# A change to a kernel

A Trainium2 kernel in raw Bass. Each change is traced through the code before it is run; then its result is given, and at the end why.

## The inputs

The reference program's inputs, by name, type and shape:

~~~text
x: float32 [1, 2048, 256]
ctx_1024: float32 [1, 1601, 256]
mask_1x1xSxS2_ff0: float32 [1, 1, 2048, 1601]
mask_BxS2_bk0: bool [1, 1601]
L0_attn_Wq: float32 [256, 256]
L0_attn_Wk: float32 [256, 256]
L0_attn_Wv: float32 [256, 256]
L0_attn_Wo: float32 [256, 256]
L0_attn_rel: float32 [16, 129]
L0_attn_ln_gamma: float32 [256]
L0_attn_ln_beta: float32 [256]
L0_xattn_wq: float32 [256, 256]
L0_xattn_bq: float32 [256]
L0_xattn_wk: float32 [256, 256]
L0_xattn_bk: float32 [256]
L0_xattn_wv: float32 [256, 256]
L0_xattn_bv: float32 [256]
L0_xattn_wo: float32 [256, 256]
L0_xattn_bo: float32 [256]
L0_ffn_w_gate: float32 [768, 256]
L0_ffn_w_up: float32 [768, 256]
L0_ffn_w_down: float32 [256, 768]
L1_attn_w_qkv: float32 [256, 768]
L1_attn_b_qkv: float32 [768]
L1_attn_w_out: float32 [256, 256]
L1_attn_b_out: float32 [256]
L1_xattn_Wq: float32 [256, 256]
L1_xattn_bq: float32 [256]
L1_xattn_Wkv: float32 [512, 256]
L1_xattn_bkv: float32 [512]
L1_xattn_qn_w: float32 [16]
L1_xattn_qn_b: float32 [16]
L1_xattn_kn_w: float32 [16]
L1_xattn_kn_b: float32 [16]
L1_xattn_Wo: float32 [256, 256]
L1_xattn_bo: float32 [256]
L1_ffn_Wg: float32 [256, 8]
L1_ffn_W1: float32 [8, 256, 1024]
L1_ffn_W2: float32 [8, 1024, 256]
~~~

## The kernel

This version passes the check below. Parts that the changes do not touch are left out, as marked.

~~~python
from contextlib import ExitStack
import concourse.bass as bass
from concourse import mybir
from concourse.alu_op_type import AluOpType as ALU
FP32 = mybir.dt.float32
BF16 = mybir.dt.bfloat16
INT32 = mybir.dt.int32
UINT8 = mybir.dt.uint8
ACT = mybir.ActivationFunctionType
AX = mybir.AxisListType
P = 128
T = 2048
D = 256
FT = D // P
NT = T // P
TC = 1601
CT = -(-TC // P)
H = 16
DH = D // H
BANK = 512
CHUNK = 1024
PARTS = 3
# ... lines 23 to 27 left out
def cols_of(n, size=BANK):
    return [(c, min(c + size, n)) for c in range(0, n, size)]
class Mem:
# ... lines 31 to 41 left out
    def sb(self, name, shape, dtype=FP32):
        return self.stack.enter_context(self.nc.sbuf_tensor(f"{self.tag}_{name}", shape, dtype))
    def ps(self, name, shape, dtype=FP32):
        return self.stack.enter_context(self.nc.psum_tensor(f"{self.tag}_{name}", shape, dtype))
    def sem(self, name):
        self.sems.append(self.nc.alloc_semaphore(f"{self.tag}_{name}"))
# ... lines 48 to 51 left out
        ps = [m.ps(f"ps{b}", [P, BANK]) for b in range(2)]
# ... lines 53 to 75 left out
def project_split(nc, tag, jobs, v_job, scan=None):
    R = 4
    with ExitStack() as st:
        m = Mem(nc, st, tag)
        ps = [m.ps(f"ps{b}", [P, BANK]) for b in range(R)]
        pv = [m.ps(f"pv{b}", [P, BANK]) for b in range(2)]
        whole = [m.sb(f"whole{b}", [P, BANK]) for b in range(2)]
        rest = [m.sb(f"rest{b}", [P, BANK]) for b in range(R)]
        parts = [m.sb(f"parts{b}", [P, PARTS, BANK], BF16) for b in range(R)]
# ... lines 85 to 109 left out
        with nc.Block() as block:
# ... lines 111 to 125 left out
            def _(act):
# ... lines 127 to 131 left out
                for n, (j, f, lo, hi) in enumerate(work):
                    w = hi - lo
                    if j[0] is None:
                        src = j[1][:, f, lo:hi]
                    else:
                        act.wait_ge(done, n + 1)
                        src = ps[n % R][:, 0:w]
# ... lines 139 to 150 left out
            def _(dve):
# ... lines 152 to 156 left out
                for n, (j, f, lo, hi) in enumerate(work):
# ... lines 158 to 162 left out
                    dve.tensor_tensor(rest[n % R][:, 0:w], whole[n % 2][:, 0:w],
                                      parts[n % R][:, 0, 0:w], ALU.subtract).then_inc(resid, 1)
# ... lines 165 to 174 left out
            def _(pool):
                for n, (j, f, lo, hi) in enumerate(work):
                    w = hi - lo
                    pool.wait_ge(second, n + 1)
                    pool.tensor_tensor(parts[n % R][:, 2, 0:w], rest[n % R][:, 0:w],
                                       parts[n % R][:, 1, 0:w], ALU.subtract).then_inc(third, 1)
            @block.sync
            def _(sp):
                for n, (j, f, lo, hi) in enumerate(work):
                    sp.wait_ge(third, n + 1)
                    for t in range(PARTS):
                        at = PARTS - 1 - t if j[6] else t
                        sp.dma_start(j[5][f * P:(f + 1) * P, at, lo:hi],
                                     parts[n % R][:, t, 0:hi - lo]).then_inc(stored[n % R], 16)
# ... lines 189 to 195 stand in the diff
    rows_e = rows_m + PARTS
    loads = 8 + (mode == "rel")
    def rows_of(kt):
        return min(P, nk - kt * P)
# ... lines 200 to 255 stand in the diff
    for k in range(H):
        START.append(START[-1] + sum(map(is_slot, plan(k))))
# ... lines 258 to 263 stand in the diff
        k = h - 1 if isinstance(h, int) else 4
        slots = [e for e in plan(k) if is_slot(e)]
        return start_of(h - 1) + max(n for n, e in enumerate(slots) if e[:2] == ("unit", 1)) + 1
    def out_turned(h):
        k = h + 1 if isinstance(h, int) else 4
        slots = [e for e in plan(k) if is_slot(e)]
        return start_of(h + 1) + slots.index(("out", 1)) + 1
    with ExitStack() as st:
        m = Mem(nc, st, tag)
        q_exp = [m.sb(f"q_exp{b}", [P, T], BF16) for b in range(2)]
# ... lines 274 to 280 stand in the diff
        max_neg = m.sb("max_neg", [P, NT])
        max_rest = m.sb("max_rest", [P, NT])
        max_bf = m.sb("max_bf", [P, P], BF16)
        max_row = m.sb("max_row", [PARTS * NT, P], BF16)
# ... lines 285 to 292 stand in the diff
        max_in = [m.sem(f"max_in{b}") for b in range(2)]
        row_in = [m.sem(f"row_in{b}") for b in range(2)]
        consts = m.sem("consts")
        key_in = m.sem("key_in")
        v_set = m.sem("v_set")
        passed = m.sem("passed")
        v_tail = m.sem("v_tail")
        v_in = m.sem("v_in")
        scored = m.sem("scored")
        expd = m.sem("expd")
        pv_done = m.sem("pv_done")
        filled = m.sem("filled")
        emptied = m.sem("emptied")
        neg_done = m.sem("neg_done")
        cut = m.sem("cut")
# ... lines 308 to 314 stand in the diff
        def per_head(body):
            def program(eng, looped=H // 2 - 1):
                for h in (0, 1):
                    body(eng, h, 0, h)
                with eng.Fori(1, looped) as pair:
                    for b in range(2):
                        body(eng, 2 * pair + b, pair, b)
# ... lines 322 to 329 stand in the diff
                def operands(q, k, sem, h):
                    for dst, src, order in ((q, q_dram, (0, 1, 0)), (k, k_dram, (1, 2, 2))):
                        head = src[bass.ds(h * DH, DH), :, :]
                        sp.dma_start(dst[0:3 * DH, :], head.rearrange("d t n -> (d t) n")).then_inc(sem, 16)
                        for n, t in enumerate(order):
                            sp.dma_start(dst[(3 + n) * DH:(4 + n) * DH, :], head[:, t, :]).then_inc(sem, 16)
                def load_exp(h, b):
# ... lines 337 to 349 stand in the diff
                        sp.dma_start(q_exp[b][rows_m + t:rows_m + t + 1, :].rearrange("o (i q) -> o i q", i=NT),
                                     max_row[t * NT:(t + 1) * NT, :]).then_inc(row_in[b], 16)
                if mode == "row":
                    sp.wait_ge(consts, n_consts)
                    for k in k_max + k_exp:
                        sp.dma_start(k[PAIRS:PAIRS + 1, :], key_row).then_inc(key_in, 16)
# ... lines 356 to 360 left out
                def body(sp, h, pair, b):
# ... lines 362 to 365 left out
                    if k + 3 < H:
                        load_max(h + 3, 1 - b)
                per_head(body)(sp, H // 2 - 2)
            @block.tensor
            def _(pe):
# ... lines 371 to 479 stand in the diff
                        everything(False)
# ... lines 481 to 483 left out
                    everything(False)
# ... lines 485 to 508 stand in the diff
            @block.vector
            def _(dve):
                dve.memset(max_part[:, :, :], -3.0e38).then_inc(consts, 1)
                for k in k_exp:
                    dve.memset(k[PAIRS:rows_e, :], 1.0).then_inc(consts, 1)
# ... lines 514 to 527 stand in the diff
                        dve.tensor_reduce(max_neg[:, :], max_part[:, :, :], op=ALU.max, axis=AX.X,
                                          negate=True).then_inc(neg_done, 1)
                def keep_row(h, pair, b, slot, bank):
                    dve.wait_ge(filled, slot + 1)
                    if pair is not None:
                        dve.wait_ge(row_in[b], 16 * PARTS * (pair + 1))
                    dve.tensor_copy(max_row[:, :], bank[0:PARTS * NT, 0:P // 2].bitcast(BF16))\
                        .then_inc(row_sb, 1)
                    dve.wait_ge(row_sb, h + 1)
                    dve.sem_inc(emptied, 1)
                def normalise(h, slot, bank):
                    dve.wait_ge(filled, slot + 1)
                    turned_o = bank[:, :].rearrange("q (i c) -> q i c", i=NT)
                    dve.reciprocal(denom[:, :], turned_o[:, :, DH]).then_inc(denoms, 1)
                    dve.wait_ge(denoms, h + 1)
                    dve.tensor_tensor(o_tok[:, :, bass.ds(h * DH, DH)], turned_o[:, :, 0:DH],
                                      denom[:, :].unsqueeze(2).broadcast_to([P, NT, DH]),
# ... lines 545 to 566 stand in the diff
                    pool.memset(v_head[b][:, :, :], 0.0).then_inc(v_set, 1)
                pool.wait_ge(v_set, 2)
                for b in range(2):
                    pool.memset(v_head[b][:, :, DH:DH + 1], 1.0).then_inc(v_set, 1)
# ... lines 571 to 577 stand in the diff
                        pool.tensor_copy(v_head[b][0:nk - full * P, full, 0:DH],
                                         v_sb[0:nk - full * P, full, bass.ds(h * DH, DH)]).then_inc(v_tail, 1)
                        pool.wait_ge(v_tail, h + 1)
                        pool.sem_inc(passed, 1)
                    pool.tensor_copy(v_head[b][:, 0:full, 0:DH],
                                     v_sb[:, 0:full, bass.ds(h * DH, DH)]).then_inc(v_in, 1)
                def split_max(h):
                    pool.wait_ge(neg_done, h + 1)
                    at_least(pool, row_sb, h)
                    pool.sem_inc(passed, 1)
                    pool.tensor_copy(max_bf[:, 0:NT], max_neg[:, :]).then_inc(cut, 1)
                    pool.wait_ge(cut, 4 * h + 1)
                    pool.tensor_tensor(max_rest[:, :], max_neg[:, :], max_bf[:, 0:NT],
                                       ALU.subtract).then_inc(cut, 1)
                    pool.wait_ge(cut, 4 * h + 2)
                    pool.sem_inc(passed, 1)
                    pool.tensor_copy(max_bf[:, NT:2 * NT], max_rest[:, :]).then_inc(cut, 1)
                    pool.wait_ge(cut, 4 * h + 3)
                    pool.tensor_tensor(max_bf[:, 2 * NT:3 * NT], max_rest[:, :], max_bf[:, NT:2 * NT],
                                       ALU.subtract).then_inc(cut, 1)
# ... lines 598 to 604 left out
def project_norm(nc, tag, x_tok, src_fm=None, w=None, bias=None, ones=None, resid=1.0, eps=LN_EPS,
                 out=None, addend=None):
    out = x_tok if out is None else out
    KF = 0 if src_fm is None else src_fm.shape[1]
    with ExitStack() as st:
        m = Mem(nc, st, tag)
        ps = [m.ps(f"ps{b}", [P, BANK]) for b in range(2)] if KF else None
# ... lines 612 to 624 left out
        with nc.Block() as block:
            if KF:
                @block.tensor
                def _(pe):
                    for t in range(NT):
                        if t >= 2:
                            pe.wait_ge(summed, t - 1)
                        for k in range(KF):
                            last = pe.matmul(ps[t % 2][:, 0:D], src_fm[:, k, t * P:(t + 1) * P], w[:, k, :],
                                             start=k == 0, stop=k == KF - 1 and bias is None)
                        if bias is not None:
                            last = pe.matmul(ps[t % 2][:, 0:D], ones[0:1, :], bias[0:1, :],
# ... lines 637 to 639 left out
            def _(dve):
                src = y if KF or addend is not None else x_tok
# ... lines 642 to 671 left out
        lin, cen, sq, dev, inv = ([m.sb(f"{n}{b}", [P, BANK]) for b in range(2)]
                                  for n in ("lin", "cen", "sq", "dev", "inv"))
# ... lines 674 to 754 left out
        ps = [m.ps(f"ps{b}", [P, BANK]) for b in range(2)]
# ... lines 756 to 760 left out
        through = [sum(g[0] <= n for g in groups) for n in range(len(jobs))]
# ... lines 762 to 803 left out
def quantised_ffn(nc, tag, x_tok, x_fm, wg, wu, gate, magic_cell):
    X, G, U, HID, O = range(5)
# ... lines 806 to 816 left out
        ps = [m.ps(f"ps{b}", [P, BANK]) for b in range(4)]
# ... lines 818 to 956 left out
E = 8
# ... lines 958 to 964 left out
        ps, cum, tot = (m.ps(n, [P, BANK])[:, 0:NT * E].rearrange("p (t e) -> p t e", t=NT)
                        for n in ("logits", "cum", "tot"))
# ... lines 967 to 980 left out
        row = m.sb("row", [P, NT])
# ... lines 982 to 984 left out
        expd = m.sem("expd")
# ... lines 986 to 1014 left out
                def then(ins):
                    n[0] += 1
                    ins.then_inc(step, 1)
                    dve.wait_ge(step, n[0])
# ... lines 1019 to 1052 left out
def experts(nc, tag, x_tok, slot, back, gate_keep, w1, w2, rows_dram, res_dram, zero_done, addend, ident):
    with ExitStack() as st:
# ... lines 1055 to 1071 left out
        def at_least(eng, sem, value):
            if not (isinstance(value, int) and value <= 0):
                eng.wait_ge(sem, value)
# ... lines 1075 to 1082 left out
        with nc.Block() as block:
# ... lines 1084 to 1117 left out
            def _(pe):
                def body(pe, e, pair, b):
                    pe.wait_ge(x_in[b], 16 * (pair + 1))
                    at_least(pe, copied, e)
                    for k in range(FT):
                        for t in range(CAPT):
                            last = pe.transpose(pt[:, k, t * P:(t + 1) * P], xin[b][:, t, k * P:(k + 1) * P],
# ... lines 1125 to 1128 left out
                    for f in range(HET):
                        at_least(pe, gelued, e * HET + f - 3)
                        for k in range(FT):
                            last = pe.matmul(ph[f % 4][:, :], w1s[b][:, k, f * P:(f + 1) * P], xfm[b][:, k, :],
# ... lines 1133 to 1135 left out
                    for t in range(CAPT):
                        at_least(pe, kept, e * CAPT + t - 1)
                        for f in range(HET):
                            last = pe.matmul(pr[t][:, :], hid[b][:, f, t * P:(t + 1) * P], w2s[b][:, f, :],
# ... lines 1140 to 1167 left out
def load(nc, tag, pairs):
    with ExitStack() as st:
        done = Mem(nc, st, tag).sem("done")
        with nc.Block() as block:
            @block.sync
            def _(sp):
                for dst, src in pairs:
                    sp.dma_start(dst, src, allow_slow_non_contiguous=True).then_inc(done, 16)
                sp.wait_ge(done, 16 * len(pairs))
def begin_load(nc, triples):
    with nc.Block() as block:
        @block.sync
        def _(sp):
            for dst, src, sem in triples:
                sp.dma_start(dst, src, allow_slow_non_contiguous=True).then_inc(sem, 16)
# ... lines 1183 to 1190 left out
    return v.rearrange("(f p) -> p f", p=P)
def row_everywhere(v):
# ... lines 1193 to 1206 stand in the diff
            def _(sp):
# ... lines 1208 to 1215 stand in the diff
                def then(ins):
                    n[0] += 1
                    ins.then_inc(step, 1)
                    dve.wait_ge(step, n[0])
                dve.wait_ge(got, 32)
                then(dve.memset(lin[:, 0, 0:P - 1], NEG))
                then(dve.tensor_scalar(lin[:, 0, P - 1:2 * P - 1], r[:, 0, 0:MAXREL], r[:, 0, MAXREL:MAXREL + 1],
                                       None, ALU.subtract))
                then(dve.memset(lin[:, 0, 2 * P - 1:W], 0.0))
                then(dve.memset(lin[:, 1, 0:P], 0.0))
# ... lines 1226 to 1236 stand in the diff
    with ExitStack() as st:
        m = Mem(nc, st, tag)
        own, every = m.sb("own", [P, 1]), m.sb("every", [P, 1])
        reduced, spread, set_ = m.sem("reduced"), m.sem("spread"), m.sem("set")
        with nc.Block() as block:
            @block.vector
            def _(dve):
                dve.tensor_reduce(own[:, :], largest[:, :], op=ALU.max, axis=AX.X).then_inc(reduced, 1)
                dve.wait_ge(spread, 1)
                dve.tensor_scalar(flag[:, :], every[0:1, :], 0.0, None, ALU.is_gt).then_inc(set_, 1)
# ... lines 1247 to 1259 left out
def decoder(nc, a, out, stop=99, dump=None):
    Mem.retired.clear()
    with ExitStack() as top:
# ... lines 1263 to 1270 left out
        eye, neg_eye, group_mean = (c32[:, n, :] for n in range(3))
        eye_bf, flip = c16[:, 0, :], c16[:, 1, :]
        bands = c16[:, 2:4, :]
        before, ones_sq = c16[:, 4, :], c16[:, 5, :]
# ... lines 1275 to 1286 stand in the diff
            load(nc, "l0", [(x_tok[:, :, :], x_rows),
                            (c32[:, :, :], a["const32"].rearrange("c p n -> p c n")),
                            (wide16[:, :, :], a["const16"].rearrange("c p n -> p c n"))])
            prepare(nc, "p1", [lambda d: d.tensor_copy(c16[:, :, :], wide16[:, :, :])])
        prepare(nc, "p0", [lambda d: d.memset(ones[:, :], 1.0),
# ... lines 1292 to 1298 stand in the diff
                m = Mem(nc, st, tag)
                fm = m.sb("fm", [P, FT, T])
# ... lines 1301 to 1317 left out
        with ExitStack() as st:
            m = Mem(nc, st, "a0")
            v_sb = m.sb("v_sb", [P, NT, D])
            with ExitStack() as inner:
# ... lines 1322 to 1330 left out
                project_norm(nc, "a0n", x_tok, out=o_tok)
                to_feature_major(nc, "a0t", o_tok, fm, eye, gamma, beta)
# ... lines 1333 to 1339 stand in the diff
            mask_in = [m.sem(f"mask_in{n}") for n in range(4)]
            mask_rows = a["mask_1x1xSxS2_ff0"][0, 0].rearrange("(t p) n -> p t n", p=P)
            v_sb = m.sb("v_sb", [P, CT, D])
            flag = m.sb("flag", [1, 1], INT32)
            largest = m.sb("largest", [P, NT])
            with ExitStack() as inner:
# ... lines 1346 to 1363 left out
                project_split(nc, "x0s", [(w[0], fm, T, 0.25, cols[0], q_dram, False),
                                          (w[1], ctx, TC, 1.0, cols[1], kx_dram, True)], (w[2], ctx, TC, vb, v_sb),
# ... lines 1366 to 1372 stand in the diff
            gate = m.sb("gate", [P, F0T, T])
# ... lines 1374 to 1393 left out
        with ExitStack() as st:
# ... lines 1395 to 1410 left out
            attention(nc, "a1a", T, "tri", q_dram, k_dram, v_sb, o_tok, eye, flip=flip, bands=bands,
                      ident_bf=eye_bf)
        with ExitStack() as st:
            m = Mem(nc, st, "x1")
            v_sb = m.sb("v_sb", [P, CT, D])
            key_row = m.sb("key_row", [1, TC], BF16)
# ... lines 1417 to 1450 left out
            slot, back = m.sb("slot", [P, NT], mybir.dt.uint32), m.sb("back", [P, NT], mybir.dt.uint32)
# ... lines 1452 to 1511 left out
~~~

## The check

Each version is built for the chip and then run in the instruction-level simulator with its race detector on. The run must end, and the outputs must be finite and agree with the reference within bounds. A version can fail by a data race, a semaphore race, a deadlock, NaN or inf, wrong values, a read of memory that it has not written, or a refusal by the build. The simulator fills memory that was never written with NaN and refuses most reads of bytes that still belong to an earlier tile. The race detector takes semaphore waits and drains, with what follows from them, as order. Queue order serves between TensorE's matmuls and transposes, except in the row-tile case below; on another engine it does not order a compute instruction's write after an earlier compute instruction's read, whatever the distance. It also counts as data races, when nothing orders them, two engines on one PSUM bank and 32-partition quadrant, reads included; two matmuls from different row tiles of one tiling mode into one bank and quadrant; and two Pool instructions in which different Q7 cores both read or both write the same 16 partitions, the cores being counted from each operand's start partition. A wait on an engine's compute instruction covers its earlier compute instructions. Most reads of SBUF or PSUM bytes last written under another tensor's name are refused, padding included.

## Change 1, to the kernel above

~~~diff
--- before.py
+++ after.py
@@ -189,7 +189,8 @@
                 for b in range(R):
                     sp.wait_ge(stored[b], 16 * PARTS * len(work[b::R]))
 def attention(nc, tag, nk, mode, q_dram, k_dram, v_sb, o_tok, ident, flip=None, bands=None,
-              band_dram=None, key_row=None, mask_sb=None, mask_flag=None, neg_eye=None, ident_bf=None):
+              band_dram=None, band_rows=None, key_row=None, mask_sb=None, mask_flag=None, neg_eye=None,
+              ident_bf=None, group=2):
     causal = mode in ("rel", "tri")
     KT = -(-nk // P)
     rows_m = PAIRS + (mode == "row")
@@ -200,56 +201,66 @@
     def first_q(kt):
         return kt * P if causal else 0
     def chunks(kt):
-        return [(max(lo, first_q(kt)), hi) for lo, hi in cols_of(T, CHUNK) if hi > first_q(kt)]
+        return [(max(lo, first_q(kt)), hi) for lo, hi in cols_of(T) if hi > first_q(kt)]
     STEPS = [(kt, c) for kt in range(KT) for c in chunks(kt)]
     NC = len(STEPS)
     FIRST_OF = [min(n for n, s in enumerate(STEPS) if s[0] == kt) for kt in range(KT)] + [NC]
-    UNITS = [(i, c, lo, hi) for i in range(NT)
-             for c, (lo, hi) in enumerate(cols_of((i + 1) * P if causal else nk))]
+    GROUPS = [list(range(kt, min(kt + group, KT))) for kt in range(0, KT, group)]
+    NG = len(GROUPS)
+    def key_pieces(i):
+        n = (i + 1) * P
+        return [(max(hi - BANK, 0), hi) for hi in range(n, 0, -BANK)]
+    UNITS = []
+    if causal:
+        UNITS = [("keys", i, c, lo, hi) for i in range(NT) for c, (lo, hi) in enumerate(key_pieces(i))]
+    else:
+        whole, rest = nk // BANK, nk % BANK
+        at_once = BANK // rest
+        for i0 in range(0, NT, at_once):
+            tiles = range(i0, min(i0 + at_once, NT))
+            UNITS += [("keys", i, c, c * BANK, (c + 1) * BANK) for i in tiles for c in range(whole)]
+            UNITS.append(("rest", tiles, whole, whole * BANK, nk))
     NU = len(UNITS)
-    SWITCH = 5 if causal else 9
+    SWITCH = 4 if causal else 8
     TURN = SWITCH + 2
-    weight = [T - first_q(kt) for kt in range(KT)]
-    split = NU - int(round(NU * sum(weight[:SWITCH]) / sum(weight)))
+    width = [hi - lo for _, (lo, hi) in STEPS]
+    late_steps, early_steps = range(FIRST_OF[SWITCH]), range(FIRST_OF[SWITCH], NC)
+    split = NU - int(round(NU * sum(width[n] for n in late_steps) / sum(width)))
     def shared_out(units, steps):
-        total, given, at, out = sum(weight[s] for s in steps), 0, 0, {}
-        for s in steps:
-            given += weight[s]
+        total, given, at, out = sum(width[n] for n in steps), 0, 0, {}
+        for n in steps:
+            given += width[n]
             end = round(len(units) * given / total)
-            out[s] = units[at:end]
+            out[n] = units[at:end]
             at = end
         return out
-    LATE = shared_out(list(range(split, NU)), range(SWITCH))
-    EARLY = shared_out(list(range(split)), range(SWITCH, KT))
+    LATE = shared_out(list(range(split, NU)), late_steps)
+    EARLY = shared_out(list(range(split)), early_steps)
     def plan(k):
         events = []
-        for kt in range(KT):
-            todo = []
-            if kt < SWITCH and k + 1 < H:
-                todo = [("unit", 1, u) for u in LATE[kt]]
-            if kt >= SWITCH and k + 2 < H:
-                todo = [("unit", 2, u) for u in EARLY[kt]]
-            def some(turns_left):
-                n = -(-len(todo) // turns_left)
-                events.extend(todo[:n])
-                del todo[:n]
-            chunks_here = range(FIRST_OF[kt], FIRST_OF[kt + 1])
-            for n in chunks_here:
+        for g, kts in enumerate(GROUPS):
+            steps = range(FIRST_OF[kts[0]], FIRST_OF[kts[-1] + 1])
+            for n in steps:
                 events.append(("score", n))
-                some(chunks_here[-1] - n + 2)
-            if kt > 0:
-                events.append(("v", 0, kt - 1))
-            elif k > 0:
-                events.append(("v", 1, KT - 1))
-            some(1)
-            if kt == 2 and k > 0:
+                if n in LATE and k + 1 < H:
+                    events += [("unit", 1, u) for u in LATE[n]]
+                if n in EARLY and k + 2 < H:
+                    events += [("unit", 2, u) for u in EARLY[n]]
+                if n == steps[len(steps) // 2]:
+                    if g > 0:
+                        events.append(("v", 0, g - 1))
+                    elif k > 0:
+                        events.append(("v", 1, NG - 1))
+            if 2 in kts and k > 0:
                 events.append(("out", 1))
-            if kt == TURN and k + 1 < H:
+            if TURN in kts and k + 1 < H:
                 events.append(("max", 1))
         return events
-    RING = 3
+    RING = 5
+    BANKS = 2
     PER_HEAD = NU + 2
-    assert PER_HEAD % RING == 0 and NC % 2 == 0
+    PAD = -2 * PER_HEAD % RING
+    assert 2 * NC % BANKS == 0
     def is_slot(event):
         return event[0] in ("unit", "out", "max")
     START = [NU + split + 1]
@@ -258,6 +269,11 @@
     assert all(START[k] == START[1] + (k - 1) * PER_HEAD for k in range(1, H - 1))
     def start_of(h):
         return START[h] if isinstance(h, int) else (h - 1) * PER_HEAD + START[1]
+    def bank_of(n, k):
+        return (n + PAD * (k // 2)) % RING
+    def freed_by(n, k):
+        first = START[k // 2 * 2] if k > 1 else 0
+        return n - RING + 1 if n - first >= RING or k < 2 else min(n - RING + 1 + PAD, first)
     def maxima_end(h):
         if isinstance(h, int) and h == 0:
             return NU
@@ -274,7 +290,7 @@
         k_exp = [m.sb(f"k_exp{b}", [P, nk], BF16) for b in range(2)]
         q_max = [m.sb(f"q_max{b}", [P, T], BF16) for b in range(2)]
         k_max = [m.sb(f"k_max{b}", [P, nk], BF16) for b in range(2)]
-        probs = [m.sb(f"probs{b}", [P, T]) for b in range(2)]
+        probs = [[m.sb(f"probs{b}_{n}", [P, T]) for n in range(group)] for b in range(2)]
         v_head = [m.sb(f"v_head{b}", [P, KT, 32]) for b in range(2)]
         o_sb = m.sb("o_sb", [P, BANK])
         max_part = m.sb("max_part", [P, NT, 4])
@@ -285,8 +301,10 @@
         denom = m.sb("denom", [P, NT])
         if mode == "rel":
             band_e = [m.sb(f"band_e{b}", [P, PARTS, 2 * P], BF16) for b in range(2)]
-            band_m = [m.sb(f"band_m{b}", [P, PARTS, 2 * P], BF16) for b in range(2)]
-        scores = [m.ps(f"scores{b}", [P, CHUNK]) for b in range(2)]
+        if causal:
+            band_m = [m.sb(f"band_m{b}", [P, BANK]) for b in range(2 if mode == "rel" else 1)]
+            summed_sb = [m.sb(f"summed_sb{b}", [P, BANK]) for b in range(RING)]
+        scores = [m.ps(f"scores{b}", [P, BANK]) for b in range(BANKS)]
         ring = [m.ps(f"ring{b}", [P, BANK]) for b in range(RING)]
         o_ps = m.ps("o_ps", [P, BANK])
         head_in = [m.sem(f"head_in{b}") for b in range(2)]
@@ -308,7 +326,7 @@
         row_sb = m.sem("row_sb")
         o_kept = m.sem("o_kept")
         denoms = m.sem("denoms")
-        n_consts = 3 + 4 * (mode == "row")
+        n_consts = 3 + 4 * (mode == "row") + 2 * (mode == "rel") + 2 * (mode == "tri")
         def at_least(eng, sem, value):
             if not (isinstance(value, int) and value <= 0):
                 eng.wait_ge(sem, value)
@@ -322,8 +340,8 @@
                 for h in range(2 * looped, H):
                     body(eng, h, h // 2, h % 2)
             return program
-        def known(h):
-            return h if isinstance(h, int) else 4
+        def known(h, b=0):
+            return h if isinstance(h, int) else 4 + b
         with nc.Block() as block:
             @block.sync
             def _(sp):
@@ -337,13 +355,15 @@
                     at_least(sp, scored, (h - 1) * NC)
                     operands(q_exp[b], k_exp[b], head_in[b], h)
                     if mode == "rel":
-                        sp.dma_start(band_e[b][:, :, :], band_dram(h, 0)).then_inc(head_in[b], 16)
+                        sp.dma_start(band_e[b][:, :, :], band_dram(h)).then_inc(head_in[b], 16)
                 def load_max(h, b):
                     if known(h) >= 2:
                         sp.wait_ge(filled, maxima_end(h - 2))
                     operands(q_max[b], k_max[b], max_in[b], h)
                     if mode == "rel":
-                        sp.dma_start(band_m[b][:, :, :], band_dram(h, 1)).then_inc(max_in[b], 16)
+                        if known(h) >= 2:
+                            sp.wait_ge(neg_done, h - 1)
+                        sp.dma_start(band_m[b][:, 0:2 * P], band_rows(h)).then_inc(max_in[b], 16)
                 def load_row(h, b):
                     sp.wait_ge(row_sb, h + 1)
                     for t in range(PARTS):
@@ -371,109 +391,104 @@
                 pe.wait_ge(consts, n_consts)
                 if mode == "row":
                     pe.wait_ge(key_in, 64)
-                def unit(u, slot, bank, b, nth, general):
-                    i, c, lo, hi = UNITS[u]
+                def unit(u, slot, free, bank, b, nth, general):
+                    kind, at, c, lo, hi = UNITS[u]
                     if u == 0:
                         pe.wait_ge(max_in[b], 16 * loads * (nth + 1))
-                    at_least(pe, emptied, slot - RING + 1)
-                    adds = []
-                    if mode == "rel":
-                        for x in (i - 1, i):
-                            if x >= 0 and lo <= x * P < hi:
-                                for t in range(PARTS):
-                                    adds.append((bank[:, x * P - lo:(x + 1) * P - lo], flip[:, :],
-                                                 band_m[b][:, t, (x - i + 1) * P:(x - i + 2) * P]))
-                    if mode == "tri" and hi == (i + 1) * P:
-                        adds.append((bank[:, i * P - lo:(i + 1) * P - lo], flip[:, :], bands[:, 1, :]))
-                    if general:
-                        adds.append((bank[:, 0:hi - lo], neg_eye[:, :], mask_sb[:, i, lo:hi]))
-                    last = pe.matmul(bank[:, 0:hi - lo], q_max[b][0:rows_m, i * P:(i + 1) * P],
-                                     k_max[b][0:rows_m, lo:hi], start=True, stop=True)
-                    for out, lhs, rhs in adds:
-                        last = pe.matmul(out, lhs, rhs, start=False, stop=True, skip_group_check=True)
+                    at_least(pe, emptied, free)
+                    w = hi - lo
+                    for n, i in enumerate([at] if kind == "keys" else at):
+                        last = pe.matmul(bank[:, n * w:(n + 1) * w], q_max[b][0:rows_m, i * P:(i + 1) * P],
+                                         k_max[b][0:rows_m, lo:hi], start=True, stop=True, skip_group_check=True)
+                        if general:
+                            last = pe.matmul(bank[:, n * w:(n + 1) * w], neg_eye[:, :], mask_sb[:, i, lo:hi],
+                                             start=False, stop=True, skip_group_check=True)
                     last.then_inc(filled, 1)
                 def score(kt, n, h, b, general):
                     lo, hi = STEPS[n][1]
-                    bank = scores[n % 2]
-                    base = lo // CHUNK * CHUNK
+                    bank = scores[(b * NC + n) % BANKS]
+                    base = lo // BANK * BANK
                     rows = rows_of(kt)
-                    at_least(pe, expd, h * NC + n - 1)
-                    pieces = [(max(lo, s), min(hi, s + BANK)) for s in range(base, base + CHUNK, BANK)
-                              if min(hi, s + BANK) > max(lo, s)]
-                    for s, e in pieces:
-                        adds = []
-                        if mode == "rel":
-                            for x in (kt, kt + 1):
-                                if s <= x * P < e:
-                                    for t in range(PARTS):
-                                        adds.append((x * P, flip[:, :], band_e[b][:, t, (x - kt) * P:(x - kt + 1) * P]))
-                        if mode == "tri" and s == kt * P:
-                            adds.append((s, flip[:, :], bands[:, 0, :]))
-                        if general:
-                            for x in range(s // P, e // P):
-                                adds.append((x * P, mask_sb[:, x, kt * P:kt * P + rows], neg_eye[:, :]))
-                        last = pe.matmul(bank[0:rows, s - base:e - base],
-                                         k_exp[b][0:rows_e, kt * P:kt * P + rows],
-                                         q_exp[b][0:rows_e, s:e], start=True, stop=True)
-                        for a, (x, lhs, rhs) in enumerate(adds):
-                            last = pe.matmul(bank[0:rows, x - base:x - base + P], lhs, rhs, start=False,
+                    at_least(pe, expd, h * NC + n - BANKS + 1)
+                    last = pe.matmul(bank[0:rows, lo - base:hi - base], k_exp[b][0:rows_e, kt * P:kt * P + rows],
+                                     q_exp[b][0:rows_e, lo:hi], start=True, stop=True)
+                    if mode == "rel":
+                        end = min((kt + 2) * P, T)
+                        if lo < end:
+                            x0, x1 = max(lo, kt * P), min(hi, end)
+                            for t in range(PARTS):
+                                last = pe.matmul(bank[0:rows, x0 - base:x1 - base], flip[:, :],
+                                                 band_e[b][:, t, x0 - kt * P:x1 - kt * P], start=False,
+                                                 stop=True, skip_group_check=True)
+                    if mode == "tri" and lo == kt * P:
+                        last = pe.matmul(bank[0:rows, lo - base:lo - base + P], flip[:, :], bands[:, 0, :],
+                                         start=False, stop=True, skip_group_check=True)
+                    if general:
+                        for x in range(lo // P, hi // P):
+                            last = pe.matmul(bank[0:rows, x * P - base:(x + 1) * P - base],
+                                             mask_sb[:, x, kt * P:kt * P + rows], neg_eye[:, :], start=False,
                                              stop=True, skip_group_check=True)
                     last.then_inc(scored, 1)
-                def times_v(kt, h, b):
-                    rows = rows_of(kt)
-                    pe.wait_ge(expd, h * NC + FIRST_OF[kt + 1])
-                    if kt == 0:
+                def times_v(g, h, b):
+                    kts = GROUPS[g]
+                    pe.wait_ge(expd, h * NC + FIRST_OF[kts[-1] + 1])
+                    if g == 0:
                         pe.wait_ge(v_in, h + 1)
                         at_least(pe, o_kept, h)
-                    i0 = kt if causal else 0
-                    tile = probs[(b * KT + kt) % 2]
-                    for j in range(4):
-                        c0 = -(-(i0 - j) // 4) if i0 > j else 0
-                        if c0 >= 4:
-                            continue
-                        last_kt = max(k for k in range(KT) if not causal or k <= 12 + j)
-                        src = tile[0:rows, :].rearrange("k (c j q) -> k c j q", c=4, j=4)[:, c0:4, j, :]
-                        mm = pe.matmul(o_ps[32 * j:32 * j + 32, c0 * P:BANK], v_head[b][0:rows, kt, :], src,
-                                       start=kt == 0, stop=kt == last_kt, tile_position=(0, 32 * j))
+                    for kt in kts:
+                        rows = rows_of(kt)
+                        i0 = kt if causal else 0
+                        tile = probs[(b * NG + g) % 2][kt - kts[0]]
+                        for j in range(4):
+                            c0 = -(-(i0 - j) // 4) if i0 > j else 0
+                            if c0 >= 4:
+                                continue
+                            last_kt = max(k for k in range(KT) if not causal or k <= 12 + j)
+                            src = tile[0:rows, :].rearrange("k (c j q) -> k c j q", c=4, j=4)[:, c0:4, j, :]
+                            mm = pe.matmul(o_ps[32 * j:32 * j + 32, c0 * P:BANK], v_head[b][0:rows, kt, :], src,
+                                           start=kt == 0, stop=kt == last_kt, tile_position=(0, 32 * j))
                     mm.then_inc(pv_done, 1)
-                def turn_max(h, slot, bank):
+                def turn_max(h, free, bank):
                     pe.wait_ge(cut, 4 * (h + 1))
-                    at_least(pe, emptied, slot - RING + 1)
+                    at_least(pe, emptied, free)
                     pe.transpose(bank[:, 0:P // 2].bitcast(BF16), max_bf[:, :],
                                  ident_bf[:, :]).then_inc(filled, 1)
-                def turn_out(h, slot, bank):
+                def turn_out(h, free, bank):
                     pe.wait_ge(o_kept, h + 1)
-                    at_least(pe, emptied, slot - RING + 1)
+                    at_least(pe, emptied, free)
                     for c in range(4):
                         last = pe.transpose(bank[:, c * P:(c + 1) * P], o_sb[:, c * P:(c + 1) * P], ident[:, :])
                     last.then_inc(filled, 1)
                 def everything(general):
                     for slot in range(NU + split):
                         u, g = (slot, 0) if slot < NU else (slot - NU, 1)
-                        unit(u, slot, ring[slot % RING], g, 0, general)
-                    turn_max(0, NU + split, ring[(NU + split) % RING])
+                        unit(u, slot, freed_by(slot, 0), ring[bank_of(slot, 0)], g, 0, general)
+                    turn_max(0, freed_by(NU + split, 0), ring[bank_of(NU + split, 0)])
                     def steps(_, h, pair, b):
+                        k = known(h, b)
                         pe.wait_ge(head_in[b], 16 * loads * (pair + 1))
                         pe.wait_ge(row_in[b], 16 * PARTS * (pair + 1))
-                        slot, place = start_of(h), START[known(h)]
-                        for event in plan(known(h)):
+                        ahead_of = start_of(h) - START[k]
+                        n = START[k]
+                        for event in plan(k):
                             if event[0] == "score":
                                 score(STEPS[event[1]][0], event[1], h, b, general)
                             elif event[0] == "v":
                                 times_v(event[2], h - event[1], (b + event[1]) % 2)
                             else:
-                                bank = ring[place % RING]
+                                bank, free = ring[bank_of(n, k)], freed_by(n, k)
+                                free = free + ahead_of if not isinstance(h, int) else free
                                 if event[0] == "unit":
                                     ahead = event[1]
-                                    unit(event[2], slot, bank, (b + ahead) % 2, pair + (b + ahead) // 2, general)
+                                    unit(event[2], n, free, bank, (b + ahead) % 2, pair + (b + ahead) // 2, general)
                                 elif event[0] == "out":
-                                    turn_out(h - 1, slot, bank)
+                                    turn_out(h - 1, free, bank)
                                 else:
-                                    turn_max(h + 1, slot, bank)
-                                slot, place = slot + 1, place + 1
+                                    turn_max(h + 1, free, bank)
+                                n += 1
                     per_head(steps)(pe)
-                    times_v(KT - 1, H - 1, 1)
-                    turn_out(H - 1, START[H], ring[START[H] % RING])
+                    times_v(NG - 1, H - 1, 1)
+                    turn_out(H - 1, freed_by(START[H], H - 1), ring[bank_of(START[H], H - 1)])
                 if mode == "mask":
                     flag = pe.value_load(mask_flag, min_val=0, max_val=1)
                     with pe.If(flag == 0):
@@ -485,24 +500,25 @@
             @block.scalar
             def _(act):
                 def keep_out(h):
-                    act.wait_ge(pv_done, (h + 1) * KT)
+                    act.wait_ge(pv_done, (h + 1) * NG)
                     if known(h) > 0:
                         act.wait_ge(filled, out_turned(h - 1))
                     act.activation(o_sb[:, :], o_ps[:, :], ACT.Copy).then_inc(o_kept, 1)
                 def body(act, h, pair, b):
-                    k = known(h)
-                    for kt in range(KT):
-                        rows = rows_of(kt)
-                        for n in range(FIRST_OF[kt], FIRST_OF[kt + 1]):
-                            lo, hi = STEPS[n][1]
-                            base = lo // CHUNK * CHUNK
-                            act.wait_ge(scored, h * NC + n + 1)
-                            if n == FIRST_OF[kt]:
-                                at_least(act, pv_done, h * KT + kt - 1)
-                            act.activation(probs[(b * KT + kt) % 2][0:rows, lo:hi],
-                                           scores[n % 2][0:rows, lo - base:hi - base],
-                                           ACT.Exp).then_inc(expd, 1)
-                        if kt == 0 and k > 0:
+                    k = known(h, b)
+                    for g, kts in enumerate(GROUPS):
+                        for kt in kts:
+                            rows = rows_of(kt)
+                            for n in range(FIRST_OF[kt], FIRST_OF[kt + 1]):
+                                lo, hi = STEPS[n][1]
+                                base = lo // BANK * BANK
+                                act.wait_ge(scored, h * NC + n + 1)
+                                if n == FIRST_OF[kts[0]]:
+                                    at_least(act, pv_done, h * NG + g - 1)
+                                act.activation(probs[(b * NG + g) % 2][kt - kts[0]][0:rows, lo:hi],
+                                               scores[(b * NC + n) % BANKS][0:rows, lo - base:hi - base],
+                                               ACT.Exp).then_inc(expd, 1)
+                        if g == 0 and k > 0:
                             keep_out(h - 1)
                 per_head(body)(act)
                 keep_out(H - 1)
@@ -514,14 +530,36 @@
                 if mode == "row":
                     for q in q_exp + q_max:
                         dve.memset(q[PAIRS:PAIRS + 1, :], 1.0).then_inc(consts, 1)
+                if mode == "rel":
+                    for band in band_m:
+                        dve.memset(band[:, 2 * P:4 * P], 0.0).then_inc(consts, 1)
+                if mode == "tri":
+                    dve.memset(band_m[0][:, P:4 * P], 0.0).then_inc(consts, 1)
+                    dve.tensor_copy(band_m[0][:, 0:P], bands[:, 0, :]).then_inc(consts, 1)
                 dve.wait_ge(consts, n_consts)
-                def take(u, h, slot, bank):
-                    i, c, lo, hi = UNITS[u]
+                def back_to_front(band, w):
+                    line = band[:, 0:w]
+                    return bass.AP(line.tensor, line.offset + w - 1, [line.ap[0], [-1, w]])
+                def take(u, h, b, slot, at_bank):
+                    kind, at, c, lo, hi = UNITS[u]
+                    w, bank = hi - lo, ring[at_bank]
                     if u == 0:
                         at_least(dve, neg_done, h)
                     dve.wait_ge(filled, slot + 1)
-                    dve.tensor_reduce(max_part[:, i, c:c + 1], bank[:, 0:hi - lo], op=ALU.max,
-                                      axis=AX.X).then_inc(emptied, 1)
+                    if kind == "rest":
+                        tiles = bank[:, 0:len(at) * w].rearrange("q (i k) -> q i k", k=w)
+                        dve.tensor_reduce(max_part[:, at[0]:at[-1] + 1, c], tiles, op=ALU.max,
+                                          axis=AX.X).then_inc(emptied, 1)
+                    elif causal and hi == (at + 1) * P:
+                        band = band_m[b if mode == "rel" else 0]
+                        if not isinstance(slot, int):
+                            dve.sem_inc(passed, 1)
+                        dve.tensor_tensor_reduce(summed_sb[at_bank][:, 0:w], bank[:, 0:w], back_to_front(band, w), 1.0,
+                                                 -3.0e38, ALU.add, ALU.max,
+                                                 max_part[:, at, c:c + 1]).then_inc(emptied, 1)
+                    else:
+                        dve.tensor_reduce(max_part[:, at, c:c + 1], bank[:, 0:w], op=ALU.max,
+                                          axis=AX.X).then_inc(emptied, 1)
                     if u == NU - 1:
                         dve.wait_ge(emptied, slot + 1)
                         at_least(dve, cut, 4 * h)
@@ -545,22 +583,23 @@
                                       ALU.mult).then_inc(emptied, 1)
                 for slot in range(NU + split):
                     u, g = (slot, 0) if slot < NU else (slot - NU, 1)
-                    take(u, g, slot, ring[slot % RING])
-                keep_row(0, None, 0, NU + split, ring[(NU + split) % RING])
+                    take(u, g, g, slot, bank_of(slot, 0))
+                keep_row(0, None, 0, NU + split, ring[bank_of(NU + split, 0)])
                 def body(dve, h, pair, b):
-                    slot, place = start_of(h), START[known(h)]
-                    for event in filter(is_slot, plan(known(h))):
-                        bank = ring[place % RING]
+                    k = known(h, b)
+                    slot, n = start_of(h), START[k]
+                    for event in filter(is_slot, plan(k)):
+                        bank = ring[bank_of(n, k)]
                         if event[0] == "unit":
-                            take(event[2], h + event[1], slot, bank)
+                            take(event[2], h + event[1], (b + event[1]) % 2, slot, bank_of(n, k))
                         elif event[0] == "out":
                             normalise(h - 1, slot, bank)
                         else:
                             keep_row(h + 1, pair, b, slot, bank)
-                        slot, place = slot + 1, place + 1
+                        slot, n = slot + 1, n + 1
                 per_head(body)(dve)
                 dve.wait_ge(emptied, START[H])
-                normalise(H - 1, START[H], ring[START[H] % RING])
+                normalise(H - 1, START[H], ring[bank_of(START[H], H - 1)])
             @block.gpsimd
             def _(pool):
                 for b in range(2):
@@ -571,7 +610,7 @@
                 pool.memset(max_bf[:, :], 0.0).then_inc(v_set, 1)
                 pool.wait_ge(v_set, 5)
                 def copy_v(h, b):
-                    at_least(pool, pv_done, (h - 1) * KT)
+                    at_least(pool, pv_done, (h - 1) * NG)
                     pool.sem_inc(passed, 1)
                     full = nk // P
                     if full < KT:
@@ -1193,14 +1232,14 @@
     return v.unsqueeze(0).broadcast_to([P, v.shape[0]])
 def by_head(v):
     return bass.AP(v.tensor, 0, [[0, P // DH], [1, DH], [1, 1]])
-def build_bands(nc, tag, rel, rel_back, band_dram):
+def build_bands(nc, tag, rel, rel_back, band_dram, band_line):
     W = 3 * P
     with ExitStack() as st:
         m = Mem(nc, st, tag)
         r = m.sb("r", [H, 2, MAXREL + 1])
         lin = m.sb("lin", [H, 2, W])
         rest = m.sb("rest", [H, 2, W])
-        parts = m.sb("parts", [H, 2, PARTS, W], BF16)
+        parts = m.sb("parts", [H, PARTS, W], BF16)
         got, step, out = m.sem("got"), m.sem("step"), m.sem("out")
         with nc.Block() as block:
             @block.sync
@@ -1208,8 +1247,9 @@
                 sp.dma_start(r[:, 0, :], rel).then_inc(got, 16)
                 sp.dma_start(r[:, 1, :], rel_back).then_inc(got, 16)
                 sp.wait_ge(step, 12)
-                sp.dma_start(band_dram, parts[:, :, :, :]).then_inc(out, 16)
-                sp.wait_ge(out, 16)
+                sp.dma_start(band_dram, parts[:, :, :]).then_inc(out, 16)
+                sp.dma_start(band_line, lin[:, 0, :]).then_inc(out, 16)
+                sp.wait_ge(out, 32)
             @block.vector
             def _(dve):
                 n = [0]
@@ -1226,11 +1266,11 @@
                 then(dve.tensor_scalar(lin[:, 1, P:2 * P], r[:, 1, 1:MAXREL + 1], r[:, 1, 0:1], None,
                                        ALU.subtract))
                 then(dve.memset(lin[:, 1, 2 * P:W], NEG))
-                then(dve.tensor_copy(parts[:, :, 0, :], lin[:, :, :]))
-                then(dve.tensor_tensor(rest[:, :, :], lin[:, :, :], parts[:, :, 0, :], ALU.subtract))
-                then(dve.tensor_copy(parts[:, :, 1, :], rest[:, :, :]))
-                then(dve.tensor_tensor(lin[:, :, :], rest[:, :, :], parts[:, :, 1, :], ALU.subtract))
-                then(dve.tensor_copy(parts[:, :, 2, :], lin[:, :, :]))
+                then(dve.tensor_copy(parts[:, 0, :], lin[:, 0, :]))
+                then(dve.tensor_tensor(rest[:, 0, :], lin[:, 0, :], parts[:, 0, :], ALU.subtract))
+                then(dve.tensor_copy(parts[:, 1, :], rest[:, 0, :]))
+                then(dve.tensor_tensor(rest[:, 1, :], rest[:, 0, :], parts[:, 1, :], ALU.subtract))
+                then(dve.tensor_copy(parts[:, 2, :], rest[:, 1, :]))
                 then(dve.memset(rest[:, 0, 0:1], 0.0))
 def mask_state(nc, tag, largest, flag):
     RMAX = bass.bass_isa.ReduceOp.max
@@ -1275,12 +1315,16 @@
         q_dram = nc.dram_tensor("q_parts", [D, PARTS, T], BF16).ap()
         k_dram = nc.dram_tensor("k_parts", [D, PARTS, T], BF16).ap()
         kx_dram = nc.dram_tensor("kx_parts", [D, PARTS, TC], BF16).ap()
-        band_dram = nc.dram_tensor("bands", [H, 2, PARTS, 3 * P], BF16).ap()
+        band_dram = nc.dram_tensor("bands", [H, PARTS, 3 * P], BF16).ap()
+        band_line = nc.dram_tensor("band_lines", [H, 3 * P], FP32).ap()
         rows_dram = nc.dram_tensor("expert_rows", [2 * T, D], FP32).ap()
         res_dram = nc.dram_tensor("expert_results", [T, D], FP32).ap()
-        def band_of(h, which):
-            line = band_dram[bass.ds(h, 1), which, :, 0:2 * P]
+        def band_of(h):
+            line = band_dram[bass.ds(h, 1), :, 0:2 * P]
             return bass.AP(band_dram.tensor, line.offset, [[1, P], [3 * P, PARTS], [1, 2 * P]])
+        def band_rows_of(h):
+            line = band_line[bass.ds(h, 1), 0:2 * P]
+            return bass.AP(band_line.tensor, line.offset, [[1, P], [1, 2 * P]])
         x_rows = a["x"][0].rearrange("(t p) d -> p t d", p=P)
         with ExitStack() as st:
             wide16 = Mem(nc, st, "l0w").sb("wide16", [P, len(CONST16), P])
@@ -1292,7 +1336,7 @@
                            lambda d: d.memset(cells[:, 0:2], 0.0),
                            lambda d: d.memset(cells[:, 2:3], MAGIC),
                            lambda d: d.memset(cells[:, 3:4], QN_EPS)])
-        build_bands(nc, "bands", a["L0_attn_rel"], a["rel_back"], band_dram)
+        build_bands(nc, "bands", a["L0_attn_rel"], a["rel_back"], band_dram, band_line)
         fm_spare = o_tok[:, :, :].rearrange("p t d -> p (t d)").rearrange("p (f n) -> p f n", f=FT)
         def close(tag, w_dram, b_dram, resid, after_load=None):
             with ExitStack() as st:
@@ -1333,7 +1377,7 @@
                 project_split(nc, "a0s", [(w[0], fm, T, 0.25, zero_col, q_dram, False),
                                           (w[1], fm, T, 1.0, zero_col, k_dram, True)], (w[2], fm, T, vb, v_sb))
             attention(nc, "a0a", T, "rel", q_dram, k_dram, v_sb, o_tok, eye, flip=flip, band_dram=band_of,
-                      ident_bf=eye_bf)
+                      band_rows=band_rows_of, ident_bf=eye_bf)
         with ExitStack() as st:
             m = Mem(nc, st, "x0")
             mask_sb = m.sb("mask", [P, NT, TC])
@@ -1366,7 +1410,7 @@
                               scan=(mask_sb, mask_in, largest))
                 mask_state(nc, "x0f", largest, flag)
             attention(nc, "x0a", TC, "mask", q_dram, kx_dram, v_sb, o_tok, eye, mask_sb=mask_sb,
-                      mask_flag=flag[0:1, 0:1], neg_eye=neg_eye, ident_bf=eye_bf)
+                      mask_flag=flag[0:1, 0:1], neg_eye=neg_eye, ident_bf=eye_bf, group=1)
         with ExitStack() as st:
             m = Mem(nc, st, "f0")
             wd = m.sb("wd", [P, F0T, D])
~~~

### Trace

1. Hunks in order.
- Signature: gains `band_rows` and `group=2`.
- Planning: 512-column `chunks`, new `GROUPS`, `key_pieces`, `UNITS`, `SWITCH`, `plan`, `RING = 5`, `BANKS = 2`, `PAD`, then `bank_of` and `freed_by`.
- Buffers: `probs` per group member, fp32 `band_m`, `summed_sb`, one-bank `scores`.
- `n_consts` and `known(h, b)` change.
- Sync: `band_dram(h)`, and a `neg_done` wait before `band_rows(h)`.
- Tensor: `unit`, `score`, `times_v`, turns, ring walk.
- Scalar: grouping and `pv_done` counts. Vector: band constants, `tensor_tensor_reduce`, ring walk. Pool: `NG`.
- `build_bands`: smaller `parts`, new `band_line`. Call sites: new arguments, and `group=1` for the mask call.

2. PSUM space. `scores` takes 2 banks, `ring` 5, `o_ps` 1: 8 of 8. Before it was 4+3+1. It fits.

3. SBUF. Causal modes add 16 KiB of `probs`, 10 KiB of `summed_sb` and at most about 1 KiB of bands. "row" adds 16 KiB of `probs`. The mask call holds 16*1601*4 = 102464 bytes of mask, but keeps two `probs` tiles through `group=1` and allocates no `summed_sb`. The rest of each scope is partly left out, so no total can be formed. The visible attention buffers in "rel" are near 90 KiB.

4. Counts. Causal: `NC` = 4*(4+3+2+1) = 40 and `NU` = 4*(1+2+3+4) = 40. `FIRST_OF[4]` = 16. Late width is 7424 of 17408, so 17 late units and `split` = 23. `PER_HEAD` = 42 and `PAD` = -84 % 5 = 1. For nk = 1601: `whole` = 3, `rest` = 65, `at_once` = 7, tile groups 7, 7 and 2, so `NU` = 51. `NC` = 52, late 31, `split` 20, `PER_HEAD` 53, `PAD` = 4. Both `2 * NC` are even. `len(at)*w` is at most 455, inside a bank.

5. Does the looped ring name the right bank? In the loop k is 4+b, so the bank is `(START[4+b] + j + 2*PAD) % 5`. Pair 1 really has slot START[2]+j. Since START[4] = START[2]+84 and 84+1 = 85, the two agree. The non-causal shift is 106+4 = 110, also a multiple of 5. The tail heads 14 and 15 use k//2 = 7 with literal slots, which agrees too.

6. Is a bank freed before reuse? Inside a pair the last user is n-5, needing `emptied` n-4, which `freed_by` gives. At a pair start the last user m < first satisfies m ≡ n+PAD. Causal, n = first: m = first-4, and the wait is first-3. For n = first+4, n-5+1 equals first, a slot whose bank is different; the true m is first-5, and `min(..., first)` waits for first, which is enough. With PAD = 4, n = first: m = first-1, wait first. For n = first+1 the true m is first-5, and the wait is again first. All slots below first were issued earlier by the tensor queue, so no cycle arises. In the loop `free + ahead_of` shifts both forms by the same pair offset.

7. Is `summed_sb[at_bank]` rewritten unordered on the Vector engine? The Trainium skill, on VectorE, gives no completion safety from queue position alone. Here the old `emptied` reaches the tensor wait, the matmul raises `filled`, and `dve.wait_ge(filled, slot + 1)` precedes the new write. The chain orders it. `max_part` is reused only after u = 0 waits `neg_done` ≥ h, and the reduction at NU-1 waits `emptied` slot+1.

8. Do the bands reach the correct columns? `key_pieces(4)` for n = 640 gives (128,640) and (0,128). The first piece always ends at the diagonal and is min(512,n) wide, so the previous tile is in it. Row q of `band_rows` is line[q+j]. Reversed, column k gets line[q+w-1-k], and for in-tile key kk that is line[127+q-kk]. The score side, flipped, gives line[127-k+q]: the same value. The highest index is 127+255 = 382, below 384. For i = 0, w = 128 reads only written bytes. In "tri", reversal of `bands[:, 0, :]` matches if that table is a function of p+x, the form which the original flip use implies; its constant is outside the printed lines.

9. Who writes the band bytes first? Columns 0:256 come by DMA counted in `max_in`; the tensor queue waits for it at u = 0, and `filled` carries that to the Vector engine. Columns 256:512 are memset, counted in `n_consts` = 5, and waited. "tri" counts its memset and copy likewise. The next DMA into band h waits `neg_done` h-1, which follows every read for head h-2. In plan(h) the late units of h+1 finish before load h+3 needs `neg_done` h+2, so no cycle.

10. `build_bands`: the `then` calls count 4+2+6 = 12, matching `sp.wait_ge(step, 12)`. `lin[:, 0, :]` is no longer overwritten, since the second residue goes to `rest[:, 1, :]`. The final memset touches only `rest`. Two DMAs give 32, and the wait is for the full 32. The Trainium skill, on DMA, treats only the full count as landed, so this closes.

11. "rest" units. Each `start=True` clears the bits of the whole bank. Does that spoil an earlier tile? The optional mask matmul of tile n follows its own start directly, before tile n+1, so each sum is complete. The Trainium skill, on PSUM, says only bits are cleared and the data stay. The reduce view [P,7,65] yields [P,7] into `max_part[..., 3]`; the last group gives 2.

12. Score banks. `(b*NC+n)%2` alternates across heads because NC is even. Write n waits `expd` h*NC+n-1, covering the exponential of n-2. In "rel" kt = 3, lo = 384: the first chunk (384,512) takes band columns 0:128, the next (512,1024) takes 128:256 up to end = 640. Both closed. "tri" adds only at lo == kt*P.

13. Groups. NG is 8 (causal), 13 (mask), 7 (row). `probs[(b*NG+g)%2]` follows the parity of h*NG+g. The first step of a group waits `pv_done` h*NG+g-1, covering group G-2. Each member has its own tile. `times_v(g-1)` sits mid-group g and waits `expd` through that group's last kt. Score first+2 needs only `expd` first+1, already reachable. In group 0 the previous head's last group is multiplied mid-way, then `keep_out(h-1)` waits for h*NG. `o_kept` is asked for only in group 1. No cycle. Pool's `(h-1) * NG` protects `v_head[b]` of head h-2.

14. Turns. "out" falls after group 1 (or kt 2), "max" in the group with TURN 6 or 10, after the late units. The last turn uses `freed_by(START[H], 15)`, and the Vector engine waits `emptied` START[H] before reusing `denom`.

15. The new instruction takes one PSUM input and one SBUF input, both fp32, and writes SBUF: legal by the PSUM page's limit of one PSUM tensor input. Step -1 with offset w-1 stays inside the band row. `passed` gains a Vector increment, and no printed line waits on it. The Trainium skill does not say how the builder's form of this operation treats a negative step; that remains a risk, not a finding.

16. Weighing. No printed line gives a race, stall, unwritten read or wrong index. The riskiest access is the reversed read of `band_m` with the write to `summed_sb`, closed by `dve.wait_ge(filled, slot + 1)` after the `max_in` and `emptied` waits, and by `sp.wait_ge(neg_done, h - 1)`. The forecast is that it passes, with leftover doubt on unseen space and on operand acceptance.

Verdict before the run: it passes the check (chance of passing: 71 in 100).

### Result

The version passed the check. It also gave the right result on a Trainium2 chip.

## Why change 1 passed

A near version failed with a data race:

~~~text
RaceCondition: Single-core race (core 0)
WRITE(a0a_summed_sb) without proper synchronization with prior op WRITE(a0a_summed_sb) which is DVE instruction #106, but this WRITE is only synchronized with DVE instructions through #105.
[cut]
~~~

From that version to this one:

~~~diff
--- before.py
+++ after.py
@@ -304,5 +304,5 @@
         if causal:
             band_m = [m.sb(f"band_m{b}", [P, BANK]) for b in range(2 if mode == "rel" else 1)]
-            summed_sb = m.sb("summed_sb", [P, BANK])
+            summed_sb = [m.sb(f"summed_sb{b}", [P, BANK]) for b in range(RING)]
         scores = [m.ps(f"scores{b}", [P, BANK]) for b in range(BANKS)]
         ring = [m.ps(f"ring{b}", [P, BANK]) for b in range(RING)]
@@ -541,7 +541,7 @@
                     line = band[:, 0:w]
                     return bass.AP(line.tensor, line.offset + w - 1, [line.ap[0], [-1, w]])
-                def take(u, h, b, slot, bank):
+                def take(u, h, b, slot, at_bank):
                     kind, at, c, lo, hi = UNITS[u]
-                    w = hi - lo
+                    w, bank = hi - lo, ring[at_bank]
                     if u == 0:
                         at_least(dve, neg_done, h)
@@ -553,5 +553,7 @@
                     elif causal and hi == (at + 1) * P:
                         band = band_m[b if mode == "rel" else 0]
-                        dve.tensor_tensor_reduce(summed_sb[:, 0:w], bank[:, 0:w], back_to_front(band, w), 1.0,
+                        if not isinstance(slot, int):
+                            dve.sem_inc(passed, 1)
+                        dve.tensor_tensor_reduce(summed_sb[at_bank][:, 0:w], bank[:, 0:w], back_to_front(band, w), 1.0,
                                                  -3.0e38, ALU.add, ALU.max,
                                                  max_part[:, at, c:c + 1]).then_inc(emptied, 1)
@@ -582,5 +584,5 @@
                 for slot in range(NU + split):
                     u, g = (slot, 0) if slot < NU else (slot - NU, 1)
-                    take(u, g, g, slot, ring[bank_of(slot, 0)])
+                    take(u, g, g, slot, bank_of(slot, 0))
                 keep_row(0, None, 0, NU + split, ring[bank_of(NU + split, 0)])
                 def body(dve, h, pair, b):
@@ -590,5 +592,5 @@
                         bank = ring[bank_of(n, k)]
                         if event[0] == "unit":
-                            take(event[2], h + event[1], (b + event[1]) % 2, slot, bank)
+                            take(event[2], h + event[1], (b + event[1]) % 2, slot, bank_of(n, k))
                         elif event[0] == "out":
                             normalise(h - 1, slot, bank)
~~~

The fragile place is the by-product output of `tensor_tensor_reduce`, which nothing reads but which is still a write. The first five causal units are all diagonal pieces, in slots 0 to 4, so the writes follow one another directly on the Vector engine. The near version gave them one `summed_sb`. `dve.wait_ge(filled, slot + 1)` orders slot n only behind what its matmul waited for, `emptied` n-4, so the write of slot n-1 stays uncovered. The message says this: two writes of `a0a_summed_sb`, the earlier being DVE #106, with order only through #105. The pair is likely slots 0 and 1, because the wait on `consts` covers the memsets before them.

Here `summed_sb[at_bank]` uses the ring index. The last writer of a copy is the last diagonal user of that bank. The tensor queue waits for the bank to be emptied through `freed_by` before the matmul raises `filled`, so the same wait now orders the scratch write. The shift by `PAD` keeps this true between head pairs. The part played by `dve.sem_inc(passed, 1)` alone is not run.

The trace in hindsight. The forecast was right. Step 7 decided it: it followed old `emptied`, tensor wait, matmul and `filled` to the new scratch write, and step 6 supplied the bank counts across pairs. Two steps hold a false statement. Step 3 gives "at most about 1 KiB of bands"; that holds for "rel" (3072 to 4096 bytes), but "tri" had no `band_m` and gains 2048 bytes. Step 13 says that `o_kept` is asked for only in group 1; in the mask call, with `group=1`, `turn_out` also waits for it after group 2. That wait also comes after group 0, so no cycle follows. The verdict depends on neither. The result settles the doubts on SBUF space and on acceptance of the step of -1, which the chip run also gave correctly. Step 3 left its total open for lack of printed allocations, and step 8 assumed the form of the left-out constant `bands`.

To carry over. When a fused reduction adds an output that nobody reads, trace that output as a write: index its copies by the slot ring whose existing empty-and-fill waits already separate two uses, and recheck this where the ring index shifts.
